# A change to a kernel

A Trainium2 kernel in raw Bass. Each change is traced through the code before it is run; then its result is given, and at the end why.

## The inputs

From the reference program:

~~~python
kernel_name = 'mk_conv_seq_d2_conv_nchw128_4f1c5e'
~~~

The reference program's inputs, by name, type and shape:

~~~text
x: float32 [4, 128, 64, 64]
L0_conv_norm_w: float32 [128]
L0_conv_norm_b: float32 [128]
L0_conv_qkv_w: float32 [384, 128]
L0_conv_qkv_b: float32 [384]
L0_conv_proj_w: float32 [128, 128]
L0_conv_proj_b: float32 [128]
L1_conv_w1: float32 [128, 128, 3, 3]
L1_conv_g1: float32 [128]
L1_conv_b1: float32 [128]
L1_conv_w_off: float32 [18, 128, 3, 3]
L1_conv_b_off: float32 [18]
L1_conv_w2: float32 [128, 128, 3, 3]
L1_conv_g2: float32 [128]
L1_conv_b2: float32 [128]
~~~

## The kernel

This version passes the check below. Parts that the changes do not touch are left out, as marked.

~~~python
# ... lines 1 to 3 stand in the diff
F32 = mybir.dt.float32
F16 = mybir.dt.float16
I32 = mybir.dt.int32
ALU = mybir.AluOpType
ACT = mybir.ActivationFunctionType
AX = mybir.AxisListType
B, C, HH, WW = 4, 128, 64, 64
N = HH * WW
# ... lines 12 to 23 stand in the diff
TW = 4
GROUPS = B * N // 128
GPI = N // 128
HALF = 16
NHALF = GROUPS // HALF
WR = TW + 2 + 2 * 2
WC = 12
KW = WR * WC
REACH = 2.0
SY = 2 * 6 + 1
SX = 2 * 5 + 1
PASSES = SY * SX
SLOTS = WW // TW + 2
# ... lines 37 to 43 stand in the diff
W_QKV, W_PROJ = 0, 3 * C
W_1 = W_PROJ + C
W_2 = W_1 + TAPS * C
W_OFF = W_2 + TAPS * C
W_MM = W_OFF + TAPS * NOFF
V_NW, V_NB, V_BQ, V_BK, V_BV, V_BP, V_G1, V_B1, V_G2, V_B2 = range(W_MM, W_MM + 10)
W_BOFF = W_MM + 10
W_ALL = W_BOFF + NOFF
K_ID, K_GRP, K_JR = 0, 128, 256
# ... lines 53 to 57 left out
K_ALL = K_CB + 6
GN_STEPS = 9
L1_VAR1, L1_AB1, L1_MAX, L1_FLAG, L1_VAR2, L1_AB2 = 2, 5, 6, 9, 11, 14
FIN = 5
def build(nc, x, weights, consts, out):
    x1_dram = nc.dram_tensor("x1_scratch", [B, C, N], F32, kind="Internal").ap()
# ... lines 64 to 67 left out
    with ctx:
        def sem(name):
            return ctx.enter_context(nc.semaphore(name))
        def sb_in(scope, name, shape, dt):
            return scope.enter_context(nc.sbuf_tensor(name, shape, dt))
        WF = sb_in(ctx, "weights_f32", [128, W_ALL], F32)
        WH = sb_in(ctx, "weights_hi", [128, W_MM], F16)
        WL = sb_in(ctx, "weights_lo", [128, W_MM], F16)
        CN = sb_in(ctx, "constants", [128, K_ALL], F32)
        OW1 = sb_in(ctx, "offset_w_hi_lo", [128, TAPS, 2 * NOFF], F16)
        OW2 = sb_in(ctx, "offset_w_hi_zero", [128, TAPS, 2 * NOFF], F16)
        SM = sb_in(ctx, "small", [128, 64], F32)
        ZT = sb_in(ctx, "zeros_f16", [128, 768], F16)
        CNT = sb_in(ctx, "pass_counts", [1, 6], I32)
        HIGH = sb_in(ctx, "offset_high", [128, GPI, NOFF], F32)
        ident = CN[:, K_ID:K_ID + 128]
        l0 = ExitStack()
        XIN = sb_in(l0, "x_image", [128, N], F32)
        HNh = sb_in(l0, "h_hi", [128, N], F16)
        HNl = sb_in(l0, "h_lo", [128, N], F16)
        Qh = sb_in(l0, "q_hi", [128, N], F16)
# ... lines 89 to 110 stand in the diff
        Y = sb_in(l1, "y1_then_z", [128, B, N], F32)
        OFF = sb_in(l1, "offsets", [128, B * 32, NOFF], F32)
        BS = sb_in(l1, "bn_stats", [128, B * NCH, 6], F32)
# ... lines 114 to 118 left out
        HT = sb_in(l1a, "h1_rows", [128, 4, 512], F32)
        OE = sb_in(l1a, "offset_rows", [128, 2, 512], F32)
        OR = sb_in(l1a, "offset_parts", [128, B * 32, 2 * NOFF], F32)
# ... lines 122 to 124 left out
        HX = sb_in(l1b, "row_hats", [128, 2, HALF, TAPS, WR], F32)
        HY = sb_in(l1b, "col_hats", [128, 2, HALF, TAPS, WC], F32)
        SS = sb_in(l1b, "interp", [128, 2, TAPS, KW], F32)
# ... lines 128 to 136 left out
        PS = ctx.enter_context(nc.psum_tensor("psum", [128, 8, 512], F32))
        s_w = sem("weights_loaded")
        s_k = sem("constants_loaded")
        s_zf = sem("zero_rows_stored")
        s_open = sem("opened")
        s_set = sem("setup_steps")
        s_wh = sem("weights_hi_ready")
        s_ws = sem("weights_ready")
# ... lines 145 to 150 stand in the diff
        s_xs = [sem(f"xt_stored{i}") for i in range(2)]
        s_ld = [sem(f"windows_loaded{i}") for i in range(NBUF)]
        s_fx = [sem(f"final_loaded{i}") for i in range(B)]
        s_fo = sem("final_stored")
# ... lines 155 to 166 stand in the diff
            l1="bn_steps", l1p="bn_rstd", fl="flag_product", fz="z_cleared", fr="final_sum", fa="final_relu")
        s = {k: sem(v) for k, v in names.items()}
        def after(eng, key, count):
            eng.wait_ge(s[key], count + OPEN)
        def stored(eng, slot_sem, n):
            eng.wait_ge(slot_sem, n * 16 + OPEN)
# ... lines 173 to 176 left out
        def _(sp):
            sp.dma_start(WF[:, :], weights).then_inc(s_w, 16)
# ... lines 179 to 209 stand in the diff
                    for y in range(8):
                        slot = (b * IMG_ROWS + (GUARD + 8 * rb + y)) * PITCH + 1
                        dst = bass.AP(xt_dram.tensor, slot * (2 * C), [[2 * C, WW // TW], [SLOTS * 2 * C, TW], [1, 2 * C]])
                        sp.dma_start(dst, XS[64 * (y % 2):64 * (y % 2) + 64, rb % 2, y // 2, :]).then_inc(s_xs[rb % 2], 16)
# ... lines 214 to 221 left out
            with sp.Fori(0, ny) as iy:
                with sp.Fori(0, nx) as ix:
                    with sp.Fori(0, B) as b:
                        for i in range(HH // TW):
# ... lines 226 to 228 left out
                            for a in range(WC // TW):
                                src = bass.AP(xt_dram.tensor, (slot + a) * (2 * C),
# ... lines 231 to 236 left out
            for i in range(4 * B):
                after(sp, "fa", i + 1)
                sp.dma_start(out[i // 4, :, 1024 * (i % 4):1024 * (i % 4) + 1024], FX[:, i, :]).then_inc(s_fo, 16)
            sp.wait_ge(s_fo, 4 * B * 16)
        @block.gpsimd
# ... lines 242 to 270 stand in the diff
                po.memset(t[:, HH + 1, :], 0.0)
                po.memset(t[:, 1:HH + 1, 0:1], 0.0)
                po.memset(t[:, 1:HH + 1, WW + 1:WW + 2], 0.0).then_inc(s_pz, 1)
            after(po, "l1", L1_VAR1)
            po.tensor_tensor(SM[:, 12:13], SM[:, 11:12], SM[:, 0:1], ALU.pow).then_inc(s["l1p"], 1)
# ... lines 276 to 314 left out
            after(po, "l1", L1_VAR2)
            po.tensor_tensor(SM[:, 22:23], SM[:, 21:22], SM[:, 0:1], ALU.pow).then_inc(s["l1p"], 1)
# ... lines 317 to 377 stand in the diff
                               ACT.Copy).then_inc(s["ye"], 1)
            def conv1_image(b, first):
# ... lines 380 to 393 left out
            def h1_staged(m, par):
                after(act, "xt", m + 1)
                act.wait_ge(s_xs[par], (m - par) * 64 + OPEN)
                src = PS[:, 4 + par, :].rearrange("p (t c) -> p t c", c=C)
                act.activation(XS[:, par, :, 0:C], src, ACT.Copy).then_inc(s["xth"], 1)
            def offset_rows(m, par):
                after(act, "of", m + 1)
                after(act, "ot", m - 1)
                for y in range(2):
                    band = slice(256 * y, 256 * y + 256)
                    dst = OE[0:2 * NOFF, par, band].rearrange("p (t r x) -> p t r x", r=TW, x=TW)
                    src = PS[0:2 * NOFF, par, band].rearrange("p (r t x) -> p t r x", r=TW, x=TW)
                    last = act.activation(dst, src, ACT.Copy)
                last.then_inc(s["oe"], 1)
# ... lines 408 to 414 stand in the diff
                    if rb < NCH:
                        after(act, "hp", n - 3)
                        after(act, "xt", n - 3)
                        ys = Y[:, bass.ds(b, 1), 512 * rb:512 * rb + 512].rearrange("p a n -> p (a n)")
                        act.activation(HT[:, rb % 4, :], ys, ACT.Relu, scale=SM[:, 13:14], bias=SM[:, 15:16]).then_inc(s["hA"], 1)
# ... lines 420 to 485 left out
        def _(ve):
            step = [0]
            def link(ins):
                step[0] += 1
                ins.then_inc(s_set, 1)
                ve.wait_ge(s_set, step[0])
# ... lines 492 to 497 stand in the diff
            ve.wait_ge(s_pz, 4)
            oh = WH[:, W_OFF:W_MM].rearrange("p (k o) -> p k o", k=TAPS)
            ol = WL[:, W_OFF:W_MM].rearrange("p (k o) -> p k o", k=TAPS)
# ... lines 501 to 563 stand in the diff
                ins = ve.bn_stats(ST6[:, c, :], XIN[:, 512 * c:512 * c + 512])
                if c == NCH - 1:
                    ins.then_inc(s["gn"], 1)
            def gn_channel(b):
                g0 = b * GN_STEPS
                after(ve, "gn", g0 + 1)
                ve.tensor_copy(SM[:, 40:41], ST6[:, NCH - 1, 1:2])
# ... lines 571 to 580 stand in the diff
                ve.tensor_scalar(SM[:, 7:8], SM[:, 6:7], -1.0, EPS, ALU.mult, ALU.add).then_inc(s["gn"], 1)
            def gn_affine(b):
                g0 = b * GN_STEPS
                after(ve, "rs", b + 1)
                ve.tensor_tensor(SM[:, 16:17], SM[:, 8:9], vec(V_NW), ALU.mult).then_inc(s["gn"], 1)
                after(ve, "gn", g0 + 7)
                ve.tensor_tensor(SM[:, 17:18], SM[:, 9:10], SM[:, 16:17], ALU.mult).then_inc(s["gn"], 1)
                after(ve, "gn", g0 + 8)
                ve.tensor_tensor(SM[:, 18:19], vec(V_NB), SM[:, 17:18], ALU.subtract).then_inc(s["gn"], 1)
                after(ve, "gn", g0 + 9)
            def h_affine(b, c):
                xc = XIN[:, 512 * c:512 * c + 512]
                ve.tensor_scalar(xc, xc, SM[:, 16:17], SM[:, 18:19], ALU.mult, ALU.add).then_inc(s["h32"], 1)
            def h_lo(b, c):
                after(ve, "hh", b * NCH + (c + 1))
                sl = slice(512 * c, 512 * c + 512)
                ve.tensor_tensor(HNl[:, sl], XIN[:, sl], HNh[:, sl], ALU.subtract).then_inc(s["hl"], 1)
# ... lines 598 to 604 stand in the diff
                    h_affine(0, c)
                if c:
                    h_lo(0, c - 1)
            def image(b, more):
                for u in range(3 * NCH):
# ... lines 610 to 630 stand in the diff
                ve.bn_stats(bs, PS[:, bank, :]).then_inc(s["bs"], 1)
            def conv1_image(b, first):
# ... lines 633 to 660 left out
            def offset_finish(b):
                f0 = b * FIN
# ... lines 663 to 669 stand in the diff
                after(ve, "fin", f0 + 2)
                ve.tensor_tensor(od, od, low, ALU.max).then_inc(s["fin"], 1)
# ... lines 672 to 690 left out
                        ve.tensor_tensor(xs[:, :, C:2 * C], src, xs[:, :, 0:C], ALU.subtract).then_inc(s["xe"], 1)
# ... lines 692 to 714 left out
                ve.tensor_tensor(lo, src, hi, ALU.subtract).then_inc(s["tl"], 1)
# ... lines 716 to 763 left out
        def _(pe):
            def three(dst, lh, ll, rh, rl, start, stop):
                pe.matmul(dst, lh, rh, start=start, stop=False)
                pe.matmul(dst, lh, rl, start=False, stop=False)
                return pe.matmul(dst, ll, rh, start=False, stop=stop)
            pe.wait_ge(s_open, 1)
# ... lines 770 to 836 stand in the diff
                        after(pe, "evl", b * (3 * NCH) + (u - 7))
                    cs = slice(512 * c, 512 * c + 512)
                    if kind < 2:
                        w = slice(kind * C, kind * C + C)
                        last = three(PS[:, u % 8, :], WH[:, w], WL[:, w], HNh[:, cs], HNl[:, cs], True, True)
                    else:
                        w = slice(2 * C, 3 * C)
                        for i in range(4):
                            m = slice(512 * c + 128 * i, 512 * c + 128 * i + 128)
# ... lines 846 to 859 stand in the diff
                    after(pe, "ye", b * NCH + (rb - 3))
                    after(pe, "bs", b * NCH + (rb - 3))
                    for k in range(TAPS):
# ... lines 863 to 865 left out
                        last = three(PS[:, rb % 4, :].rearrange("p (r w) -> p r w", w=WW), WH[:, w], WL[:, w], PDh[win], PDl[win], k == 0, k == TAPS - 1)
# ... lines 867 to 869 left out
            def offset_image(b, rbs, first):
                for rb in rbs:
                    n = b * NCH + rb
                    if rb < NCH:
                        after(pe, "hA", n + 1)
                        after(pe, "xe", n - 1)
                        for t in range(4):
                            tt = slice(128 * t, 128 * t + 128)
                            last = pe.transpose(PS[:, 4 + rb % 2, tt], HT[:, rb % 4, tt], ident)
# ... lines 879 to 881 left out
                        dst = PS[0:2 * NOFF, rb % 2, :].rearrange("p (r w) -> p r w", w=WW)
                        for k in range(TAPS):
                            dx, dy = divmod(k, 3)
                            win = (slice(None), slice(8 * rb + dx, 8 * rb + dx + 8), slice(dy, dy + WW))
                            pe.matmul(dst, OW1[:, k, :], PDh[win], start=k == 0, stop=False)
                            last = pe.matmul(dst, OW2[:, k, :], PDl[win], start=False, stop=k == TAPS - 1)
# ... lines 888 to 894 stand in the diff
                        last.then_inc(s["ot"], 1)
            offset_image(0, range(NCH), True)
# ... lines 897 to 931 left out
            with pe.Fori(0, npass) as n:
# ... lines 933 to 946 left out
                half_image(0, range(HALF), True)
                with pe.Fori(1, NHALF) as h:
# ... lines 949 to 988 stand in the diff
    from concourse.bass_utils import run_bass_kernel_spmd as run
    a = {k: np.asarray(v) for k, v in inputs.items()}
    def taps(w):
        return w.reshape(w.shape[0], C, TAPS).transpose(1, 2, 0).reshape(C, -1)
# ... lines 993 to 999 stand in the diff
    consts[:, K_ID:K_ID + 128] = np.eye(128)
    consts[:, K_GRP:K_GRP + 128] = (p[:, None] // NG_SIZE == p[None, :] // NG_SIZE) / NG_SIZE
# ... lines 1002 to 1022 left out
~~~

## The check

Each version is built for the chip and then run in the instruction-level simulator with its race detector on. The run must end, and the outputs must be finite and agree with the reference within bounds. A version can fail by a data race, a semaphore race, a deadlock, NaN or inf, wrong values, a read of memory that it has not written, or a refusal by the build. The simulator fills memory that was never written with NaN and refuses most reads of bytes that still belong to an earlier tile.

## Change 1, to the kernel above

~~~diff
--- before.py
+++ after.py
@@ -1,3 +1,4 @@
+import math
 import concourse.bass as bass
 from concourse import mybir
 from contextlib import ExitStack
@@ -12,12 +13,13 @@
 NG_SIZE = C // 32
 EPS = 1e-5
 NCH = N // 512
-SBQ = 256
-NSB = N // SBQ
-UPS = 8
-GPS = N // 256
-LAG = 3
-PSCALE = 2.0 ** 14
+QT = N // 128
+CH = 1024
+CPT = N // CH
+CPI = QT * CPT
+VW = 132
+EARLY = 8
+PSHIFT = 14.0 * math.log(2.0)
 TAPS = 9
 NOFF = 2 * TAPS
 OPEN = 64
@@ -37,7 +39,7 @@
 PITCH = TW * SLOTS
 GUARD = 64
 IMG_ROWS = HH + 2
-ROWS = 400
+ROWS = 448
 ZREP = ROWS * PITCH * 2 * C // (128 * 768)
 NBUF = 4
 SECT = ((0, 3), (3, 3), (6, 2))
@@ -89,22 +91,25 @@
         Ql = sb_in(l0, "q_lo", [128, N], F16)
         Kh = sb_in(l0, "k_hi", [128, N], F16)
         Kl = sb_in(l0, "k_lo", [128, N], F16)
-        Vh = sb_in(l0, "vT_hi", [128, N], F16)
-        Vl = sb_in(l0, "vT_lo", [128, N], F16)
-        P = sb_in(l0, "probs", [128, 2, 2, N], F32)
-        PTh = sb_in(l0, "probsT_hi", [128, 4, 512], F16)
-        PTl = sb_in(l0, "probsT_lo", [128, 4, 512], F16)
-        Oh = sb_in(l0, "attn_hi", [128, 2, SBQ], F16)
-        Ol = sb_in(l0, "attn_lo", [128, 2, SBQ], F16)
-        XR = sb_in(l0, "x_residual", [128, 2, SBQ], F32)
-        XO = sb_in(l0, "x1_out", [128, 2, SBQ], F32)
-        NM = sb_in(l0, "neg_max", [128, 2, 2, 4], F32)
-        NMF = sb_in(l0, "neg_max_row", [128, 2, 2, 1], F32)
-        LS = sb_in(l0, "chunk_sums", [128, 2, 2, 4], F32)
-        AL = sb_in(l0, "chunk_rescale", [128, 2, 2, 4], F32)
-        BE = sb_in(l0, "chunk_factor", [128, 2, 2, 4], F32)
-        TS = sb_in(l0, "sum_scratch", [128, 2, 2, 6], F32)
-        GATE = sb_in(l0, "pool_gate", [128, 4], F32)
+        Vh = sb_in(l0, "vT_hi", [128, N // 128, VW], F16)
+        Vl = sb_in(l0, "vT_lo", [128, N // 128, 128], F16)
+        P = sb_in(l0, "probs", [128, CPT, CH], F32)
+        PHh = sb_in(l0, "probs_hi", [128, CPT, 512], F16)
+        PHl = sb_in(l0, "probs_lo", [128, CPT, 512], F16)
+        PDTh = sb_in(l0, "probsT_dma_hi", [128, CPT, 4, 128], F16)
+        PDTl = sb_in(l0, "probsT_dma_lo", [128, CPT, 4, 128], F16)
+        PTh = sb_in(l0, "probsT_hi", [128, CPT, 4, 128], F16)
+        PTl = sb_in(l0, "probsT_lo", [128, CPT, 4, 128], F16)
+        ACC = sb_in(l0, "values_sum", [128, 2, VW], F32)
+        ON = sb_in(l0, "attn_rows", [128, 2, 128], F32)
+        RC = sb_in(l0, "sum_inverse", [128, 2, 1], F32)
+        XR = sb_in(l0, "x_residual", [128, 2, 128], F32)
+        XO = sb_in(l0, "x1_out", [128, 2, 128], F32)
+        NM = sb_in(l0, "neg_max", [128, 2, CPT], F32)
+        GATE = sb_in(l0, "pool_gate", [128, 1], F32)
+        NB = sb_in(l0, "exp_bias", [128, 2, CPT], F32)
+        NMF = sb_in(l0, "neg_max_row", [128, 2, 1], F32)
+        AL = sb_in(l0, "chunk_factor", [128, 2, CPT], F32)
         ST6 = sb_in(l0, "gn_stats", [128, NCH, 6], F32)
         l0.close()
         l1 = ExitStack()
@@ -145,6 +150,7 @@
         s_bp = sem("bias_product")
         s_pz = sem("pool_cleared")
         s_x = sem("image_loaded")
+        s_tr = [sem(f"probs_dma_transposed{i}") for i in range(CPT)]
         s_xr = [sem(f"residual_loaded{i}") for i in range(2)]
         s_xo = [sem(f"x1_stored{i}") for i in range(2)]
         s_xc = [sem(f"rows_loaded{i}") for i in range(4)]
@@ -155,12 +161,12 @@
         names = dict(
             gn="gn_steps", gp="gn_product", rs="gn_rstd", h32="h_affine", hh="h_hi_ready", hl="h_lo_ready",
             qkv="qkv_product", evh="qkv_hi_ready", evl="qkv_lo_ready",
-            S="scores", mx="chunk_max", exp="chunk_exp", nm="row_max", al="rescale", bc="sum_steps",
-            be="factor", pp="probs_scaled", T="probs_transposed", hi="probsT_hi_ready", lo="probsT_lo_ready",
-            av="values", oh="attn_hi_ready", ol="attn_lo_ready", pj="projected", x1="x1_ready",
+            S="scores", mx="chunk_max", nb="exp_bias_ready", exp="chunk_exp", nm="row_max", al="factor_ready", ph="probs_hi_ready", pl="probs_lo_ready",
+            T="probs_transposed", hi="probsT_hi_ready", lo="probsT_lo_ready",
+            av="values", oc="values_added", rc="sum_inverse_ready", on="attn_rows_ready", ft="attn_transposed", x1="x1_ready",
             chi="rows_hi_ready", clo="rows_lo_ready", cv="conv1", ye="y1_ready", bs="y1_stats",
             hA="h1_ready", hp="h1_split", of="offset_conv", oe="offset_rows_ready", ot="offset_transposed",
-            oc="offset_copied", xt="h1_transposed", xth="h1T_hi_ready", xe="h1T_ready",
+            ocp="offset_copied", xt="h1_transposed", xth="h1T_hi_ready", xe="h1T_ready",
             hd="distances", hb="distances_abs", hx="hats_ready", pr="interp_ready", fin="offset_steps", sh="pass_shift",
             tt="interp_transposed", th="interpT_hi_ready", tl="interpT_lo_ready", mm="sampled",
             xh="sampled_hi_ready", xl="sampled_lo_ready", c2="conv2", z="z_added", dsh="shift_steps",
@@ -179,31 +185,40 @@
             sp.dma_start(CN[:, :], consts).then_inc(s_k, 16)
             sp.dma_start(XIN[:, :], x[0]).then_inc(s_x, 16)
             sp.wait_ge(s_open, 1)
+            for b in range(B):
+                for t in range(QT):
+                    T_ = b * QT + t
+                    for j in range(CPT):
+                        U = b * CPI + t * CPT + j
+                        sp.wait_ge(s["ph"], U + 1 + OPEN)
+                        sp.wait_ge(s["av"], U - 3 + OPEN)
+                        sp.dma_start_transpose(PDTh[:, j, :, :], PHh[:, j, :]).then_inc(s_tr[j], 16)
+                        sp.wait_ge(s["pl"], U + 1 + OPEN)
+                        sp.dma_start_transpose(PDTl[:, j, :, :], PHl[:, j, :]).then_inc(s_tr[j], 16)
+                        if t == 0 and j == 3 and b + 1 < B:
+                            sp.wait_ge(s["hl"], (b + 1) * NCH + OPEN)
+                            sp.dma_start(XIN[:, :], x[b + 1]).then_inc(s_x, 16)
+                        if j == 0:
+                            sp.wait_ge(s["x1"], T_ - 1 + OPEN)
+                            sp.dma_start(XR[:, t % 2, :], x[b, :, 128 * t:128 * t + 128]).then_inc(s_xr[t % 2], 16)
+                        if j == 3 and t >= 2:
+                            sp.wait_ge(s["x1"], T_ - 1 + OPEN)
+                            sp.dma_start(x1_dram[b, :, 128 * t - 256:128 * t - 128], XO[:, t % 2, :]).then_inc(s_xo[t % 2], 16)
+                for t in (QT - 2, QT - 1):
+                    sp.wait_ge(s["x1"], b * QT + t + 1 + OPEN)
+                    sp.dma_start(x1_dram[b, :, 128 * t:128 * t + 128], XO[:, t % 2, :]).then_inc(s_xo[t % 2], 16)
+            for par in range(2):
+                sp.wait_ge(s_xo[par], B * QT // 2 * 16 + OPEN)
             sp.wait_ge(s_pz, 1)
             zeros = xt_dram.rearrange("(p a b) c -> p a (b c)", p=128, b=3)
-            for i in range(5):
-                zs = slice(i * (ZREP // 5), (i + 1) * (ZREP // 5))
-                sp.dma_start(zeros[:, zs, :], ZT[:, None, :].to_broadcast([128, ZREP // 5, 768])).then_inc(s_zf, 16)
-            def superblocks(b):
-                with sp.Fori(0, NSB // 2) as t:
-                    for par in range(2):
-                        after(sp, "x1", b * NSB + t * 2 + (par - 1))
-                        sp.dma_start(XR[:, par, :], x[b, :, bass.ds(t * (2 * SBQ) + par * SBQ, SBQ)]).then_inc(s_xr[par], 16)
-                    for par in range(2):
-                        after(sp, "x1", b * NSB + t * 2 + (par + 1))
-                        sp.dma_start(x1_dram[b, :, bass.ds(t * (2 * SBQ) + par * SBQ, SBQ)], XO[:, par, :]).then_inc(s_xo[par], 16)
-            with sp.Fori(0, B - 1) as b:
-                after(sp, "hl", (b + 1) * NCH)
-                sp.dma_start(XIN[:, :], x[b + 1]).then_inc(s_x, 16)
-                superblocks(b)
-            superblocks(B - 1)
-            for par in range(2):
-                stored(sp, s_xo[par], B * NSB // 2)
             with sp.Fori(0, B) as b:
                 for rb in range(NCH):
                     after(sp, "clo", b * NCH + (rb - 3))
                     sp.dma_start(XC[:, rb % 4, :], x1_dram[b, :, 512 * rb:512 * rb + 512]).then_inc(s_xc[rb % 4], 16)
-            sp.wait_ge(s_zf, 16 * 5)
+                    if rb < 7:
+                        zs = bass.ds(b * (ZREP // 4) + rb * (ZREP // 28), ZREP // 28)
+                        sp.dma_start(zeros[:, zs, :], ZT[:, None, :].to_broadcast([128, ZREP // 28, 768])).then_inc(s_zf, 16)
+            sp.wait_ge(s_zf, 16 * 28)
             with sp.Fori(0, B) as b:
                 for rb in range(NCH):
                     after(sp, "xe", b * NCH + (rb + 1))
@@ -242,29 +257,33 @@
         def _(po):
             for k in s:
                 po.sem_inc(s[k], OPEN)
-            for k in s_xo + s_xs:
+            for k in s_xo + s_xs + s_tr:
                 po.sem_inc(k, OPEN)
             po.sem_inc(s_open, 1)
             po.memset(ZT[:, :], 0.0).then_inc(s_pz, 1)
             po.memset(OW2[:, :, :], 0.0).then_inc(s_pz, 1)
             po.memset(SM[:, 0:1], -0.5).then_inc(s_pz, 1)
             po.memset(SM[:, 1:2], 1.0).then_inc(s_pz, 1)
-            po.wait_ge(s_pz, 4)
-            with po.Fori(0, B) as b:
+            po.memset(Vh[:, :, 128:129], 1.0).then_inc(s_pz, 1)
+            po.wait_ge(s_pz, 5)
+            after(po, "gn", 6)
+            po.tensor_tensor(SM[:, 8:9], SM[:, 7:8], SM[:, 0:1], ALU.pow).then_inc(s["rs"], 1)
+            def unit(b, t, par, j, scores, late2, late4, final):
+                if scores:
+                    U = b * CPI + t * CPT + j
+                    after(po, "exp", U + 1)
+                    po.wait_ge(s_tr[j], (b * QT + t) * 32 + OPEN)
+                    po.tensor_tensor(GATE[:, 0:1], SM[:, 0:1], SM[:, 1:2], ALU.mult)
+                    po.tensor_scalar(PHh[:, j, :], P[:, j, 0:512], 1.0, None, ALU.mult).then_inc(s["ph"], 1)
+                    after(po, "ph", U + 1)
+                    po.tensor_tensor(PHl[:, j, :], P[:, j, 0:512], PHh[:, j, :], ALU.subtract).then_inc(s["pl"], 1)
+            def rstd(b):
                 after(po, "gn", b * GN_STEPS + 6)
                 po.tensor_tensor(SM[:, 8:9], SM[:, 7:8], SM[:, 0:1], ALU.pow).then_inc(s["rs"], 1)
-                with po.Fori(0, NSB // 2) as t:
-                    for par in range(2):
-                        for i in range(2):
-                            v = b * (2 * NSB) + t * 4 + (2 * par + i)
-                            after(po, "pp", v * 4)
-                            after(po, "be", v + 1)
-                            po.tensor_tensor(GATE[:, 0:4], BE[:, par, i, :], BE[:, par, i, :], ALU.mult)
-                            for j in range(4):
-                                pj = P[:, par, i, 1024 * j:1024 * j + 1024]
-                                po.tensor_scalar(pj, pj, BE[:, par, i, j:j + 1], PSCALE, ALU.mult, ALU.mult).then_inc(s["pp"], 1)
-            after(po, "x1", B * NSB)
-            after(po, "pj", B * NSB)
+            with po.Fori(0, B - 1) as b:
+                schedule(po, b, unit, next_norm(True, rstd=lambda: rstd(b + 1)))
+            schedule(po, B - 1, unit, next_norm(False))
+            after(po, "x1", B * QT)
             po.memset(OE[:, :, :], 0.0)
             for t in (PDh, PDl):
                 po.memset(t[:, 0, :], 0.0)
@@ -317,61 +336,54 @@
         @block.scalar
         def _(act):
             act.wait_ge(s_open, 1)
-            act.wait_ge(s_set, 1)
+            act.wait_ge(s_set, 2)
             act.activation(WH[:, :], WF[:, 0:W_MM], ACT.Copy).then_inc(s_wh, 1)
-            def unit(b, sb, par, k, older, scores, late, values):
-                if late:
-                    par_, sb_ = (par, sb) if k else (1 - par, sb - 1)
-                    i, j = divmod((k - 1) % UPS, 4)
-                    U = b * (NSB * UPS) + sb * UPS + (k - 1)
-                    after(act, "mx", U + 1)
-                    after(act, "T", b * (NSB * GPS) + sb_ * GPS + (4 * j + 4 - 2 * GPS))
+            def unit(b, t, par, j, scores, late2, late4, final):
+                U = b * CPI + t * CPT + j
+                T_ = b * QT + t
+                if final and j == 0:
+                    after(act, "rc", T_ - 1)
+                    after(act, "ft", T_ - 3)
+                    act.activation(ON[:, par, :], ACC[:, par, 0:128], ACT.Copy, scale=RC[:, par, :]).then_inc(s["on"], 1)
+                if late2:
+                    after(act, "T", U - 1)
+                    after(act, "av", U - 5)
+                    act.activation(PTh[:, (j + 2) % 4, :, :].rearrange("p m q -> p (m q)"), PS[:, 4 + j % 2, :],
+                                   ACT.Copy).then_inc(s["hi"], 1)
+                if scores:
+                    after(act, "nb", U + 1)
+                    after(act, "T", U - 3)
+                    after(act, "pl", U - 3)
                     sc = PS[:, 2 * (j % 2):2 * (j % 2) + 2, :].rearrange("p a n -> p (a n)")
-                    act.activation(P[:, par_, i, 1024 * j:1024 * j + 1024], sc, ACT.Exp, bias=NM[:, par_, i, j:j + 1],
-                                   accum_out=LS[:, par_, i, j:j + 1]).then_inc(s["exp"], 1)
+                    act.activation(P[:, j, :], sc, ACT.Exp, bias=NB[:, par, j:j + 1]).then_inc(s["exp"], 1)
                     if j == 3:
-                        V = b * (2 * NSB) + sb_ * 2 + i
-                        after(act, "nm", V + 1)
-                        act.activation(AL[:, par_, i, :], NM[:, par_, i, :], ACT.Exp, scale=-1.0,
-                                       bias=NMF[:, par_, i, :]).then_inc(s["al"], 1)
-                if values is not None:
-                    back, g0 = values
-                    for g in (g0, g0 + 1):
-                        G = b * (NSB * GPS) + (sb - back) * GPS + g
-                        after(act, "T", G + 1)
-                        after(act, "av", G - 3)
-                        act.activation(PTh[:, g % 4, :], PS[:, 4 + g % 2, :], ACT.Copy).then_inc(s["hi"], 1)
-                    if g0 == 2 and older is not None:
-                        attn_out(b, sb - 2, par)
-            def attn_out(b, sb, par):
-                after(act, "av", b * (NSB * GPS) + sb * GPS + GPS)
-                act.activation(Oh[:, par, :], PS[:, 6 + par, 0:SBQ], ACT.Copy, scale=1.0 / PSCALE).then_inc(s["oh"], 1)
+                        after(act, "nm", T_ + 1)
+                        after(act, "oc", U - 7)
+                        act.activation(AL[:, par, :], NM[:, par, :], ACT.Exp, scale=-1.0, bias=NMF[:, par, :]).then_inc(s["al"], 1)
             def h_hi(b, c):
                 if c == 0:
-                    after(act, "qkv", b * 3 * NCH)
+                    after(act, "qkv", b * (3 * NCH))
                 after(act, "h32", b * NCH + (c + 1))
                 act.activation(HNh[:, 512 * c:512 * c + 512], XIN[:, 512 * c:512 * c + 512], ACT.Copy).then_inc(s["hh"], 1)
             for c in range(NCH):
                 h_hi(0, c)
             def image(b, more):
-                after(act, "av", b * NSB * GPS)
+                after(act, "av", b * CPI)
                 for u in range(3 * NCH):
                     c, kind = divmod(u, 3)
                     after(act, "qkv", b * (3 * NCH) + (u + 1))
-                    dst = (Qh, Kh, Vh)[kind][:, 512 * c:512 * c + 512]
                     if kind == 2:
-                        act.activation(dst, PS[:, u % 8, :], ACT.Copy).then_inc(s["evh"], 1)
+                        act.activation(Vh[:, 4 * c:4 * c + 4, 0:128], PS[:, u % 8, :].rearrange("p (m o) -> p m o", m=4), ACT.Copy).then_inc(s["evh"], 1)
                     else:
+                        dst = (Qh, Kh)[kind][:, 512 * c:512 * c + 512]
                         bias = SM[:, 2:3] if kind == 0 else vec(V_BK)
                         act.activation(dst, PS[:, u % 8, :], ACT.Identity, bias=bias).then_inc(s["evh"], 1)
                 schedule(act, b, unit, next_norm(more, hi=lambda c: h_hi(b + 1, c)))
-                attn_out(b, NSB - 1, (NSB - 1) % 2)
             with act.Fori(0, B - 1) as b:
                 image(b, True)
             image(B - 1, False)
-            after(act, "x1", B * NSB)
-            after(act, "pj", B * NSB)
-            act.wait_ge(s_pz, 6)
+            after(act, "x1", B * QT)
+            act.wait_ge(s_pz, 7)
             def conv1_out(m, bank):
                 after(act, "cv", m + 1)
                 act.activation(Y[:, :, :].rearrange("p b n -> p (b n)")[:, bass.ds(m * 512, 512)], PS[:, bank, :],
@@ -408,7 +420,7 @@
             def offset_pixels(m, par):
                 after(act, "ot", m + 1)
                 src = PS[:, 2 + par, :].rearrange("p (t k) -> p t k", t=4)[:, :, 0:2 * NOFF]
-                act.activation(OR[:, bass.ds(m * 4, 4), :], src, ACT.Copy).then_inc(s["oc"], 1)
+                act.activation(OR[:, bass.ds(m * 4, 4), :], src, ACT.Copy).then_inc(s["ocp"], 1)
             def offset_image(b, rbs, first):
                 for rb in rbs:
                     n = b * NCH + rb
@@ -492,6 +504,8 @@
             ve.wait_ge(s_open, 1)
             ve.wait_ge(s_w, 16)
             link(ve.tensor_scalar(WF[:, 0:C], WF[:, 0:C], float(C) ** -0.5, None, ALU.mult))
+            ve.wait_ge(s_bp, 2)
+            link(ve.tensor_copy(WF[:, 2 * C:3 * C], PS[:, 6, 0:C]))
             link(ve.tensor_scalar(SM[:, 2:3], vec(V_BQ), float(C) ** -0.5, None, ALU.mult))
             ve.wait_ge(s_wh, 1)
             link(ve.tensor_tensor(WL[:, :], WF[:, 0:W_MM], WH[:, :], ALU.subtract))
@@ -501,63 +515,53 @@
             link(ve.tensor_copy(OW1[:, :, 0:NOFF], oh))
             link(ve.tensor_copy(OW1[:, :, NOFF:2 * NOFF], ol))
             link(ve.tensor_copy(OW2[:, :, 0:NOFF], oh))
-            ve.wait_ge(s_bp, 1)
             ve.wait_ge(s_k, 16)
             boff = WF[:, W_BOFF:W_BOFF + NOFF][:, None, :].to_broadcast([128, GPI, NOFF])
             low = CN[:, K_LO:K_SH].rearrange("p (q k) -> p q k", q=GPI)
             link(ve.tensor_scalar(HIGH[:, :, :], low, float(HH + 1), None, ALU.add))
             ve.tensor_tensor(SM[:, 3:4], PS[:, 7, 0:1], vec(V_BP), ALU.add).then_inc(s_ws, 1)
             ve.wait_ge(s_ws, 1)
-            def beta(b, sb, par, i):
-                V = b * (2 * NSB) + sb * 2 + i
-                after(ve, "al", V + 1)
-                t = TS[:, par, i, :]
-                ve.tensor_tensor(t[:, 0:4], AL[:, par, i, :], LS[:, par, i, :], ALU.mult).then_inc(s["bc"], 1)
-                after(ve, "bc", V * 3 + 1)
-                ve.reduce_sum(t[:, 4:5], t[:, 0:4], AX.X).then_inc(s["bc"], 1)
-                after(ve, "bc", V * 3 + 2)
-                ve.reciprocal(t[:, 5:6], t[:, 4:5]).then_inc(s["bc"], 1)
-                after(ve, "bc", V * 3 + 3)
-                ve.tensor_scalar(BE[:, par, i, :], AL[:, par, i, :], t[:, 5:6], None, ALU.mult).then_inc(s["be"], 1)
-            def attn_out(b, sb, par):
-                after(ve, "oh", b * NSB + sb + 1)
-                ve.scalar_tensor_tensor(Ol[:, par, :], PS[:, 6 + par, 0:SBQ], 1.0 / PSCALE, Oh[:, par, :],
-                                        ALU.mult, ALU.subtract).then_inc(s["ol"], 1)
-            def x1_out(b, sb, half_sb, par):
-                after(ve, "pj", b * NSB + sb + 1)
-                ve.wait_ge(s_xr[par], (b * (NSB // 2) + half_sb + 1) * 16)
-                stored(ve, s_xo[par], b * (NSB // 2) + half_sb)
-                ve.scalar_tensor_tensor(XO[:, par, :], PS[:, 6 + par, SBQ:2 * SBQ], SM[:, 3:4], XR[:, par, :],
+            def unit(b, t, par, j, scores, late2, late4, final):
+                U = b * CPI + t * CPT + j
+                T_ = b * QT + t
+                if scores:
+                    after(ve, "S", U + 1)
+                    sc = PS[:, 2 * (j % 2):2 * (j % 2) + 2, :].rearrange("p a n -> p (a n)")
+                    ve.tensor_reduce(NM[:, par, j:j + 1], sc, AX.X, ALU.max, negate=True).then_inc(s["mx"], 1)
+                    after(ve, "mx", U + 1)
+                    ve.tensor_scalar(NB[:, par, j:j + 1], NM[:, par, j:j + 1], PSHIFT, None, ALU.add).then_inc(s["nb"], 1)
+                    if j == 3:
+                        ve.tensor_reduce(NMF[:, par, :], NM[:, par, :], AX.X, ALU.min).then_inc(s["nm"], 1)
+                if late2:
+                    after(ve, "hi", U - 1)
+                    k = (j + 2) % 4
+                    ve.tensor_tensor(PTl[:, k, :, :].rearrange("p m q -> p (m q)"), PS[:, 4 + j % 2, :],
+                                     PTh[:, k, :, :].rearrange("p m q -> p (m q)"), ALU.subtract).then_inc(s["lo"], 1)
+                if late4:
+                    values_add(b, U - 4, T_ - 1, 1 - par, j)
+                if final and j == 1:
+                    x1_out(T_ - 2, b, t, par)
+            def values_add(b, U, T_, par, j):
+                after(ve, "av", U + 1)
+                acc = ACC[:, par, 0:129]
+                src = PS[:, 6 + j % 2, 0:129]
+                if j == 0:
+                    after(ve, "al", T_ + 1)
+                    after(ve, "on", T_ - 1)
+                    ve.tensor_scalar(acc, src, AL[:, par, 0:1], None, ALU.mult).then_inc(s["oc"], 1)
+                else:
+                    after(ve, "oc", U)
+                    ve.scalar_tensor_tensor(acc, src, AL[:, par, j:j + 1], acc, ALU.mult, ALU.add).then_inc(s["oc"], 1)
+                if j == 3:
+                    after(ve, "oc", U + 1)
+                    ve.reciprocal(RC[:, par, :], ACC[:, par, 128:129]).then_inc(s["rc"], 1)
+            def x1_out(T_, b, t, par):
+                after(ve, "ft", T_ + 1)
+                ve.wait_ge(s_xr[par], (T_ - par) * 8 + 16)
+                stored_half = (T_ - par) * 8 + OPEN
+                ve.wait_ge(s_xo[par], stored_half)
+                ve.scalar_tensor_tensor(XO[:, par, :], PS[:, 4, 0:128], SM[:, 3:4], XR[:, par, :],
                                         ALU.add, ALU.add).then_inc(s["x1"], 1)
-            def unit(b, sb, par, k, older, scores, late, values):
-                if scores:
-                    i, j = divmod(k, 4)
-                    U = b * (NSB * UPS) + sb * UPS + k
-                    after(ve, "S", U + 1)
-                    sc = PS[:, 2 * (k % 2):2 * (k % 2) + 2, :].rearrange("p a n -> p (a n)")
-                    ve.tensor_reduce(NM[:, par, i, j:j + 1], sc, AX.X, ALU.max, negate=True).then_inc(s["mx"], 1)
-                    if j == 3:
-                        after(ve, "mx", U + 1)
-                        ve.tensor_reduce(NMF[:, par, i, :], NM[:, par, i, :], AX.X, ALU.min).then_inc(s["nm"], 1)
-                if values is not None:
-                    back, g0 = values
-                    for g in (g0, g0 + 1):
-                        G = b * (NSB * GPS) + (sb - back) * GPS + g
-                        after(ve, "hi", G + 1)
-                        ve.tensor_tensor(PTl[:, g % 4, :], PS[:, 4 + g % 2, :], PTh[:, g % 4, :], ALU.subtract).then_inc(s["lo"], 1)
-                        if g == g0:
-                            row_factors(b, sb, par, k, late)
-                    if g0 == 2 and older is not None:
-                        attn_out(b, sb - 2, par)
-                    if g0 == 8 and older is not None:
-                        x1_out(b, sb - 2, older, par)
-                else:
-                    row_factors(b, sb, par, k, late)
-            def row_factors(b, sb, par, k, late):
-                if late and k == 4:
-                    beta(b, sb, par, 0)
-                elif late and k == 0:
-                    beta(b, sb - 1, 1 - par, 1)
             def gn_stats(b, c):
                 if c == 0:
                     ve.wait_ge(s_x, b * 16 + 16)
@@ -571,10 +575,10 @@
                 ve.bn_aggr(SM[:, 4:6], ST6[:, :, :].rearrange("p a b -> p (a b)")).then_inc(s["gn"], 1)
                 after(ve, "gn", g0 + 2)
                 ve.scalar_tensor_tensor(SM[:, 5:6], SM[:, 4:5], SM[:, 4:5], SM[:, 5:6], ALU.mult, ALU.add).then_inc(s["gn"], 1)
-            def gn_group(b):
+            def gn_group(b, gbank):
                 g0 = b * GN_STEPS
                 after(ve, "gp", b + 1)
-                ve.tensor_copy(SM[:, 9:11], PS[:, 0, 0:2]).then_inc(s["gn"], 1)
+                ve.tensor_copy(SM[:, 9:11], PS[:, gbank, 0:2]).then_inc(s["gn"], 1)
                 after(ve, "gn", g0 + 4)
                 ve.scalar_tensor_tensor(SM[:, 6:7], SM[:, 9:10], SM[:, 9:10], SM[:, 10:11], ALU.mult, ALU.subtract).then_inc(s["gn"], 1)
                 after(ve, "gn", g0 + 5)
@@ -598,7 +602,7 @@
             for c in range(NCH):
                 gn_stats(0, c)
             gn_channel(0)
-            gn_group(0)
+            gn_group(0, 0)
             gn_affine(0)
             for c in range(NCH + 1):
                 if c < NCH:
@@ -610,21 +614,20 @@
                     c, kind = divmod(u, 3)
                     sl = slice(512 * c, 512 * c + 512)
                     after(ve, "evh", b * (3 * NCH) + (u + 1))
-                    hi, lo = ((Qh, Ql), (Kh, Kl), (Vh, Vl))[kind]
                     if kind == 2:
-                        ve.tensor_tensor(lo[:, sl], PS[:, u % 8, :], hi[:, sl], ALU.subtract).then_inc(s["evl"], 1)
+                        ve.tensor_tensor(Vl[:, 4 * c:4 * c + 4, :], PS[:, u % 8, :].rearrange("p (m o) -> p m o", m=4),
+                                         Vh[:, 4 * c:4 * c + 4, 0:128], ALU.subtract).then_inc(s["evl"], 1)
                     else:
+                        hi, lo = ((Qh, Ql), (Kh, Kl))[kind]
                         bias = SM[:, 2:3] if kind == 0 else vec(V_BK)
                         ve.scalar_tensor_tensor(lo[:, sl], PS[:, u % 8, :], bias, hi[:, sl], ALU.add, ALU.subtract).then_inc(s["evl"], 1)
                 schedule(ve, b, unit, next_norm(more, stats=lambda c: gn_stats(b + 1, c), channel=lambda: gn_channel(b + 1),
-                                                group=lambda: gn_group(b + 1), affine=lambda: gn_affine(b + 1),
+                                                group=lambda: gn_group(b + 1, 4), affine=lambda: gn_affine(b + 1),
                                                 h32=lambda c: h_affine(b + 1, c), lo=lambda c: h_lo(b + 1, c)))
-                attn_out(b, NSB - 1, (NSB - 1) % 2)
-                x1_out(b, NSB - 1, NSB // 2 - 1, (NSB - 1) % 2)
             with ve.Fori(0, B - 1) as b:
                 image(b, True)
             image(B - 1, False)
-            ve.wait_ge(s_pz, 6)
+            ve.wait_ge(s_pz, 7)
             def conv1_stats(m, bank):
                 after(ve, "ye", m + 1)
                 bs = BS[:, bass.ds(m, 1), :].rearrange("p a n -> p (a n)")
@@ -663,7 +666,7 @@
                 od = OFF[:, bass.ds(b * GPI, GPI), :]
                 oa = OR[:, bass.ds(b * GPI, GPI), 0:NOFF]
                 ob = OR[:, bass.ds(b * GPI, GPI), NOFF:2 * NOFF]
-                after(ve, "oc", b * NCH + NCH)
+                after(ve, "ocp", b * NCH + NCH)
                 ve.tensor_tensor(od, oa, ob, ALU.add).then_inc(s["fin"], 1)
                 after(ve, "fin", f0 + 1)
                 ve.tensor_tensor(od, od, boff, ALU.add).then_inc(s["fin"], 1)
@@ -770,67 +773,65 @@
             pe.wait_ge(s_w, 16)
             pe.wait_ge(s_k, 16)
             pe.matmul(PS[:, 7, 0:1], WF[:, W_PROJ:W_PROJ + C], vec(V_BV), start=True, stop=True).then_inc(s_bp, 1)
+            pe.matmul(PS[:, 6, 0:C], WF[:, 2 * C:3 * C], WF[:, W_PROJ:W_PROJ + C], start=True, stop=True).then_inc(s_bp, 1)
             pe.wait_ge(s_ws, 1)
-            def project(b, sb, par):
-                after(pe, "ol", b * NSB + sb + 1)
-                wp = slice(W_PROJ, W_PROJ + C)
-                three(PS[:, 6 + par, SBQ:2 * SBQ], WH[:, wp], WL[:, wp], Oh[:, par, :], Ol[:, par, :], True, True).then_inc(s["pj"], 1)
-            def values(b, sb, par, g):
-                G = b * (NSB * GPS) + sb * GPS + g
-                after(pe, "lo", G + 1)
-                if g == 0:
-                    after(pe, "x1", b * NSB + sb - 1)
-                for mm in range(2):
-                    m = slice(256 * g + 128 * mm, 256 * g + 128 * mm + 128)
-                    r = slice(256 * mm, 256 * mm + 256)
-                    last = three(PS[:, 6 + par, 0:SBQ], Vh[:, m], Vl[:, m], PTh[:, g % 4, r], PTl[:, g % 4, r],
-                                 g == 0 and mm == 0, g == GPS - 1 and mm == 1)
+            def scores_of(U, t, j):
+                after(pe, "exp", U - 1)
+                qs = bass.ds(t * 128, 128)
+                for e in range(2):
+                    ks = slice(CH * j + 512 * e, CH * j + 512 * e + 512)
+                    last = three(PS[:, 2 * (j % 2) + e, :], Qh[:, qs], Ql[:, qs], Kh[:, ks], Kl[:, ks], True, True)
+                last.then_inc(s["S"], 1)
+            def transposes(U, j, bank):
+                after(pe, "exp", U + 1)
+                after(pe, "lo", U - 1)
+                for m in range(4):
+                    last = pe.transpose(PS[:, bank, 128 * m:128 * m + 128], P[:, j, 512 + 128 * m:512 + 128 * m + 128], ident)
+                last.then_inc(s["T"], 1)
+            def values(U, T_, j):
+                pe.wait_ge(s_tr[j], T_ * 32 + (32 + OPEN))
+                after(pe, "oc", U - 1)
+                for m in range(8):
+                    if m == 4:
+                        after(pe, "lo", U + 1)
+                    th, tl = (PDTh, PDTl) if m < 4 else (PTh, PTl)
+                    th, tl = th[:, j, m % 4, :], tl[:, j, m % 4, :]
+                    v = 8 * j + m
+                    dst = PS[:, 6 + j % 2, 0:129]
+                    pe.matmul(dst, th, Vh[:, v, 0:129], start=m == 0, stop=False)
+                    pe.matmul(dst[:, 0:128], th, Vl[:, v, :], start=False, stop=False)
+                    last = pe.matmul(dst, tl, Vh[:, v, 0:129], start=False, stop=m == 7)
                 last.then_inc(s["av"], 1)
-            def transposes(b, sb, par, g):
-                G = b * (NSB * GPS) + sb * GPS + g
-                if g % 4 == 0:
-                    after(pe, "pp", b * (NSB * UPS) + sb * UPS + (4 + g // 4 + 1))
-                after(pe, "lo", G - 1)
-                for mm in range(2):
-                    for i in range(2):
-                        m = 256 * g + 128 * mm
-                        last = pe.transpose(PS[:, 4 + g % 2, 256 * mm + 128 * i:256 * mm + 128 * i + 128],
-                                            P[:, par, i, m:m + 128], ident)
-                last.then_inc(s["T"], 1)
-            def unit(b, sb, par, k, older, scores, late, vals):
+            def unit(b, t, par, j, scores, late2, late4, final):
+                U = b * CPI + t * CPT + j
+                T_ = b * QT + t
                 if scores:
-                    i, j = divmod(k, 4)
-                    U = b * (NSB * UPS) + sb * UPS + k
-                    after(pe, "exp", U - 1)
-                    qs = bass.ds(sb * SBQ + 128 * i, 128)
-                    for e in range(2):
-                        dst = PS[:, 2 * (k % 2) + e, :]
-                        ks = slice(1024 * j + 512 * e, 1024 * j + 512 * e + 512)
-                        last = three(dst, Qh[:, qs], Ql[:, qs], Kh[:, ks], Kl[:, ks], True, True)
-                    last.then_inc(s["S"], 1)
-                if vals is not None:
-                    back, g0 = vals
-                    for g in (g0, g0 + 1):
-                        transposes(b, sb - back, (par + back) % 2, g)
-                    if g0 or older is not None:
-                        behind, g1 = (back, g0 - 2) if g0 else (back + 1, GPS - 2)
-                        for g in (g1, g1 + 1):
-                            values(b, sb - behind, (par + behind) % 2, g)
-                    if g0 == 6 and older is not None:
-                        project(b, sb - 2, par)
-            def group_means(b):
-                after(pe, "exp", b * NSB * UPS)
+                    scores_of(U, t, j)
+                if late2:
+                    if j == 2:
+                        after(pe, "x1", T_ - 1)
+                    transposes(U - 2, (j + 2) % 4, 4 + j % 2)
+                if late4:
+                    values(U - 4, T_ - 1, j)
+                if final and j == 1:
+                    after(pe, "on", T_ - 1)
+                    after(pe, "lo", U - 2)
+                    pe.transpose(PS[:, 4, 0:128], ON[:, par, :], ident).then_inc(s["ft"], 1)
+            def group_means(b, bank):
                 after(pe, "gn", b * GN_STEPS + 3)
-                pe.matmul(PS[:, 0, 0:2], CN[:, K_GRP:K_GRP + 128], SM[:, 4:6], start=True, stop=True).then_inc(s["gp"], 1)
-            group_means(0)
+                pe.matmul(PS[:, bank, 0:2], CN[:, K_GRP:K_GRP + 128], SM[:, 4:6], start=True, stop=True).then_inc(s["gp"], 1)
+            def next_means(b):
+                after(pe, "x1", b * QT - (QT - 1))
+                group_means(b, 4)
+            group_means(0, 0)
             def image(b, more):
                 after(pe, "gn", b * GN_STEPS + 4)
                 for u in range(3 * NCH):
                     c, kind = divmod(u, 3)
+                    if u == 0:
+                        after(pe, "exp", b * CPI)
                     if u == 4:
-                        after(pe, "lo", b * NSB * GPS)
-                    if u == 6:
-                        after(pe, "x1", b * NSB)
+                        after(pe, "x1", b * QT)
                     if kind == 0:
                         after(pe, "hl", b * NCH + (c + 1))
                     if u >= 8:
@@ -846,14 +847,11 @@
                             last = three(PS[:, u % 8, 128 * i:128 * i + 128], HNh[:, m], HNl[:, m], WH[:, w], WL[:, w], True, True)
                     last.then_inc(s["qkv"], 1)
                 after(pe, "evl", (b + 1) * (3 * NCH))
-                schedule(pe, b, unit, next_norm(more, means=lambda: group_means(b + 1)))
-                for g in (GPS - 2, GPS - 1):
-                    values(b, NSB - 1, (NSB - 1) % 2, g)
-                project(b, NSB - 1, (NSB - 1) % 2)
+                schedule(pe, b, unit, next_norm(more, means=lambda: next_means(b + 1)))
             with pe.Fori(0, B - 1) as b:
                 image(b, True)
             image(B - 1, False)
-            after(pe, "x1", B * NSB)
+            after(pe, "x1", B * QT)
             with pe.Fori(0, B) as b:
                 for rb in range(NCH):
                     after(pe, "clo", b * NCH + min(rb + 2, NCH))
@@ -888,7 +886,7 @@
                         last.then_inc(s["of"], 1)
                     if rb >= 2 or not first:
                         after(pe, "oe", n - 1)
-                        after(pe, "oc", n - 3)
+                        after(pe, "ocp", n - 3)
                         for t in range(4):
                             tt = slice(128 * t, 128 * t + 128)
                             last = pe.transpose(PS[:, 2 + rb % 2, tt], OE[:, rb % 2, tt], ident)
@@ -949,40 +947,41 @@
                     half_image(h, range(HALF), False)
                 half_image(NHALF - 1, range(HALF, HALF + 2), False)
 def next_norm(more, **steps):
-    def at(static, k):
+    def at(t, j):
         if not more:
             return
-        if static == 1 and k >= LAG and "stats" in steps:
-            for c in range((k - LAG) * NCH // (UPS - LAG), (k - LAG + 1) * NCH // (UPS - LAG)):
-                steps["stats"](c)
-        when = {1: "channel", 2: "means", 3: "group", 4: "affine"}
-        if static == NSB and when.get(k) in steps:
+        k = t * CPT + j
+        if 4 <= k < 4 + NCH and "stats" in steps:
+            steps["stats"](k - 4)
+        when = {4 + NCH: "channel", 7 + NCH: "means", 8 + NCH: "group", 9 + NCH: "rstd"}
+        if when.get(k) in steps:
             steps[when[k]]()
-        u = k if static == NSB else UPS + k if static == NSB + 1 else -1
-        for name, first in (("h32", 5), ("hi", 6), ("lo", 7)):
-            if 0 <= 2 * (u - first) < NCH and name in steps:
-                for c in (2 * (u - first), 2 * (u - first) + 1):
-                    steps[name](c)
+        if k == 10 + NCH and "affine" in steps:
+            steps["affine"]()
+        for name, first in (("h32", 11), ("hi", 12), ("lo", 12)):
+            c, odd = divmod(k - NCH - first, 1)
+            if 0 <= c < NCH and name in steps:
+                steps[name](c)
     return at
 def schedule(eng, b, unit, extra):
-    def step(sb, par, older, static=None):
-        for k in range(UPS):
-            back = 1 if k >= LAG else 2
-            g0 = 2 * ((k - LAG) % UPS)
-            has = static is None or 0 <= static - back < NSB
-            scores = static is None or static < NSB
-            late = static is None or 0 < static * UPS + k <= NSB * UPS
-            if scores or has or late:
-                unit(b, sb, par, k, older, scores, late, (back, g0) if has else None)
+    def tile(t, par, static):
+        for j in range(CPT):
+            n = None if static is None else static * CPT + j
+            scores = n is None or n < CPI
+            late2 = n is None or 0 <= n - 2 < CPI
+            late4 = n is None or 0 <= n - 4 < CPI
+            final = static is None or 2 <= static < QT + 2
+            if scores or late2 or late4 or (final and j < 2):
+                unit(b, t, par, j, scores, late2, late4, final)
             if static is not None:
-                extra(static, k)
-    step(0, 0, None, 0)
-    step(1, 1, None, 1)
-    with eng.Fori(0, NSB // 2 - 1) as t:
+                extra(static, j)
+    for t in range(EARLY):
+        tile(t, t % 2, t)
+    with eng.Fori(EARLY // 2, QT // 2) as i:
         for par in range(2):
-            step(t * 2 + (2 + par), par, t)
-    step(NSB, 0, NSB // 2 - 1, NSB)
-    step(NSB + 1, 1, NSB // 2 - 1, NSB + 1)
+            tile(i * 2 + par, par, None)
+    for t in (QT, QT + 1):
+        tile(t, t % 2, t)
 def kernel(**inputs):
     import numpy as np
     import concourse.bacc as bacc
@@ -993,7 +992,7 @@
     cols = [a["L0_conv_norm_w"], a["L0_conv_norm_b"], *a["L0_conv_qkv_b"].reshape(3, C), a["L0_conv_proj_b"],
             a["L1_conv_g1"], a["L1_conv_b1"], a["L1_conv_g2"], a["L1_conv_b2"]]
     weights = np.concatenate(
-        [a["L0_conv_qkv_w"].T, a["L0_conv_proj_w"].T, taps(a["L1_conv_w1"]), taps(a["L1_conv_w2"]), taps(a["L1_conv_w_off"]),
+        [a["L0_conv_qkv_w"][0:2 * C].T, a["L0_conv_qkv_w"][2 * C:3 * C], a["L0_conv_proj_w"].T, taps(a["L1_conv_w1"]), taps(a["L1_conv_w2"]), taps(a["L1_conv_w_off"]),
          np.stack(cols, axis=1), np.broadcast_to(a["L1_conv_b_off"][None, :], (C, NOFF))], axis=1)
     p = np.arange(128)
     consts = np.zeros((128, K_ALL), np.float32)
~~~

### Trace

1. Hunks in order.
   - Constants: attention becomes 32 query tiles (`QT`) of 4 key chunks (`CPT`), so `CPI`=128; `ROWS` 448.
   - l0 tensors: new Vh/Vl, P, PH, PDT, PT, ACC, ON, RC, NB.
   - Semaphores: `s_tr[4]` added, the names list redone, `oc` reused with `ocp` for the offset copy.
   - SP: DMA transposes, XR/XO traffic, 28 zero stores.
   - Pool: `Vh` ones column, hi/lo split, `rstd`, `s_pz` totals 7.
   - Scalar: exp, PT copies, `AL`, `ON`.
   - Vector: max, `NB`, `PTl`, `values_add`, `x1_out`; group means read from `gbank`; value/projection weights fused through PSUM bank 6.
   - PE: scores in banks 0-3, transposes in 4/5, values in 6/7, final transpose and next image's group means in bank 4.
   - Schedule: `next_norm` and `schedule` rewritten.
   - Host: V weights left untransposed.

2. Weights. `PS[:, 6, 0:C]` = Wv-rows^T @ projT, which is the fused [cin, out] matrix. Vector waits `s_bp` 2 and copies it to `WF[:, 2C:3C]` as link 2; Scalar waits `s_set` 2 before making `WH`. The bias read of bank 7 also follows `s_bp` 2, so removing the separate wait loses nothing.

3. Space and zero stores. P falls from 64 KiB to 16 KiB, while PH, PDT and PT add 24 KiB against 8 KiB of old PT, so l0 shrinks. `ZREP` = 448·72·256/98304 = 84; 84/28 = 3, and b·21 + rb·3 with rb<7 covers 0..83. 4·66+128 = 392 image and guard rows fit in 448.

4. `s_pz`. Five memsets precede `po.wait_ge(s_pz, 5)`, and two more give 7; both printed late waits say 7. Vector's retained 4 still covers `OW2`. The ones column reaches PE through `ph`, SP and `s_tr`.

5. DMA transposes. Each unit adds 32 to `s_tr[j]`. PE waits `T_*32 + 32 + OPEN`, and Pool rewrites `PHh` only after `(b*QT+t)*32 + OPEN`. Only full totals are waited for, which the Trainium skill requires where transfers share a count. All are on SP, hence one transposing stream. `av` U-3 guards PDT reuse from unit U-4. `XR` for tile T_ waits `x1` T_-1; `x1_out` for tile 2 wants `s_xr[0]` at 32 and `s_xo[0]` at 16+OPEN, both reached.

6. Softmax arithmetic. `NM` = -max, `NB` adds 14 ln 2, so the peak is 16384, inside fp16. `AL` = exp(max_j - max). Column 128 of the values sums the same hi+lo probabilities, and its reciprocal cancels the scale. `values_add` at j=0 waits `al` and `on` before replacing ACC; later chunks wait `oc` U. Banks 6/7: `values(U)` waits `oc` U-1, which means unit U-2 has been read.

7. Bank 4 in the ordinary schedule. Transposes of unit U wait `lo` U-1, so unit U-2 in the same bank is done. At j=1 the final transpose waits `lo` U-2, covering the j=0 transposes of unit U-3. At j=2, `after(pe, "x1", T_ - 1)` protects that final result. These hold for t=2: U=9, unit 6 occupies bank 4, `lo` 7 is waited.

8. Does the next image's `group_means(b, 4)` have the same protection? Take image 0, `more` true. `when` puts channel at k=12, means at k=15, group at k=16, and `extra` runs after `unit`.
   - PE at k=14 (t=3, j=2): `transposes(12, 0, 4)` fills bank 4.
   - PE at k=15 (j=3): scores(15) waits `exp` 14; `transposes(13, 1, 5)` waits `exp` 14 and `lo` 12; `values(11)` waits `lo` 12, `oc` 10 and `s_tr[3]`. Then `next_means(1)` waits `x1` 32-31 = 1 and `gn` 9+3 = 12, and writes `PS[:, 4, 0:2]`.
   - Bank 4 still holds unit 12. Its readers are Scalar's `PTh` copy and Vector's `PTl` subtract, both at their k=14 step; finishing them gives `lo` 13.

9. Is there an indirect wait that covers `lo` 13?
   - `exp` 14 counts unit 13, issued on Scalar at k=13, before the k=14 copy of unit 12.
   - `gn` 12 comes from `gn_channel(1)` at Vector's k=12.
   - `x1` 1 is tile 0's, raised at t=2.
   - `oc` 10, and `s_tr[3]` for tile 2, are earlier still.
   None covers it. The matmul overwrites columns 0:2 of bank 4 with nothing ordering it after those reads. The Trainium skill on PSUM says the hardware neither arbitrates nor stalls such a pair in one bank and quadrant.

10. Do the group means survive until they are read? PE at k=16 (t=4, j=0) issues `transposes(14, 2, 4)`, again bank 4, waiting only `exp` 15 and `lo` 13. Vector at k=16 first runs its unit: `after(ve, "hi", U - 1)` with U=16 needs `hi` 15, which needs `T` 15, so those transposes have finished. Only then does `extra` call `gn_group(1, 4)` and copy `PS[:, 4, 0:2]`. It therefore reads overwritten data, not the group means, on every schedule. The statistics of image 1 are wrong, and the subtraction giving the variance may go negative, so that `pow` could give NaN.

11. After that read, `transposes(16, 0, 4)` at k=18 waits `exp` 17 and `lo` 15. Vector gives `lo` 15 and `nb` 17 inside its k=16 unit, before the copy, so this write is unordered with Vector's bank-4 read too: a second race.

12. Remaining places. `rstd` at k=17 and `affine` at k=18 are matched by `gn`/`rs` counts; h32 runs at k=19..26 and hi/lo at 20..27, all below 32 from `EARLY`=8. At the drain, k≥128 triggers nothing. QKV at the next image waits `exp`, `x1` and `evl`, which cover banks 0-7. `XIN` reload waits `hl`.

13. Weighing. The unordered bank-4 write at k=15 is met first, during image 0, and does not depend on arithmetic. Corrupted means are certain but show only later, in image 1. With the race detector on, the forecast is a data race on PSUM bank 4 between the group-means matmul and the readers of unit 12.

Verdict before the run: it fails with a data race (chance of passing: 5 in 100).

### Result

The version failed with a data race.

~~~text
PsumBankConflict: PSUM bank conflict (core 0): PE WRITE(psum) and the earlier Activation READ(psum) both use PSUM bank 4, partitions 0-31, and nothing orders them: the earlier instruction is Activation instruction #65 and engine PE is only synchronized with Activation instructions through #64.
Prior Instruction I-6470 : ACT Activation wait:S[values]>=R[Activation_tmp_6407] out=[dt.float16@probsT_hi_set:[[2048, 128], [1, 512]]] in=[dt.float32@psum_set+2048:[[4096, 128], [1, 512]], 0, 1, 0] func=ActivationFunctionType.Copy  update:S[probsT_hi_ready]++1
Current Instruction I-13696 :  PE Matmult wait:S[gn_steps]>=R[PE_tmp_13693] out=[dt.float32@psum_set+2048:[[4096, 128], [1, 2]]] in=[dt.float32@small_set+4:[[64, 128], [1, 2]], dt.float32@constants_set+128:[[1470, 128], [1, 128]]] start_tensor_calc=True stop_tensor_calc=True tile_size=(128, 128) tile_position=(0, 0)  update:S[gn_product]++1
~~~

## Trying a fix

Steps 8 to 11 found it: I-13696 is `next_means` at k=15 and I-6470, Activation #65, the copy of unit 12 from bank 4. A repair needs bank 4 idle until the copy: k=13 after `x1`. The drain's t=33 `lo` wait, b*128+131, can never be met.

~~~diff
--- before.py
+++ after.py
@@ -816,5 +816,8 @@
                 if final and j == 1:
                     after(pe, "on", T_ - 1)
-                    after(pe, "lo", U - 2)
+                    if late2:
+                        after(pe, "lo", U - 2)
+                    else:
+                        after(pe, "x1", T_ - 2)
                     pe.transpose(PS[:, 4, 0:128], ON[:, par, :], ident).then_inc(s["ft"], 1)
             def group_means(b, bank):
@@ -822,6 +825,7 @@
                 pe.matmul(PS[:, bank, 0:2], CN[:, K_GRP:K_GRP + 128], SM[:, 4:6], start=True, stop=True).then_inc(s["gp"], 1)
             def next_means(b):
-                after(pe, "x1", b * QT - (QT - 1))
+                after(pe, "x1", b * QT - (QT - 2))
                 group_means(b, 4)
+                after(pe, "gn", b * GN_STEPS + 4)
             group_means(0, 0)
             def image(b, more):
@@ -954,7 +958,8 @@
         if 4 <= k < 4 + NCH and "stats" in steps:
             steps["stats"](k - 4)
-        when = {4 + NCH: "channel", 7 + NCH: "means", 8 + NCH: "group", 9 + NCH: "rstd"}
-        if when.get(k) in steps:
-            steps[when[k]]()
+        when = {4 + NCH: ("channel",), 5 + NCH: ("means", "group"), 9 + NCH: ("rstd",)}
+        for name in when.get(k, ()):
+            if name in steps:
+                steps[name]()
         if k == 10 + NCH and "affine" in steps:
             steps["affine"]()
~~~

At k=13 the final transpose has waited for unit 10's `lo`, and `x1` 2 covers its own reader. The added `gn` wait holds unit 12's transposes until Vector has copied the means, which needs nothing from PE's k=14, so no cycle forms. In the drain, `x1` T_-2 replaces the unreachable `lo` count and protects tile 30's result. Left-out lines and the untested transposes, numerics and second phase remain the risk. Chance of passing: 77 in 100.

The patched version passed the check.

The run confirms that the patched version passes the simulator's check; it was not run on a chip. The patch cures the fault and keeps the change's pipeline. It gives up one overlap: PE's scores of unit 14 now wait for the group copy too. The drain hunk was not tested alone. The first cause's "Steps 8 to 11 found it" takes in a false claim: step 11's pair at k=18 is ordered by `x1` 3.

## Why change 1 failed

The message and the Trainium skill on PSUM give the rule: engines sharing a bank and quadrant must be ordered, because the hardware neither arbitrates nor stalls. A chip is exposed to a collision (not run), and the code also makes the group copy read overwritten data.

Before the change, the means went to bank 0 after the image's last scores. `after(pe, "exp", b * NSB * UPS)` covered that bank's readers, and the next image's first product waited for the `gn` count of the copy. Bank 4 is still in use by the pipeline, so it needs both guards written out.

For the drain the rule is that a wait may ask only for a count that can be raised without the waiting engine going on. When units run out, the guard has to cover the bank's real last reader.

The trace in hindsight. The forecast was right, by the true cause; steps 8 and 9 decided it.

Step 9, "are earlier still": `oc` 10 counts unit 9, which Vector adds at its step 13, after `x1` 1 (step 9) and `gn` 12 (step 12), and `s_tr[3]` for tile 2 needs `exp` 12, raised after `x1` 1. Neither follows the copy at step 14, so the conclusion of step 9 holds.

Step 11, "`transposes(16, 0, 4)` at k=18 waits `exp` 17 and `lo` 15": at j=2 it also waits `x1` 3, raised by Vector's step-17 `x1_out`, after the group copy. That pair is ordered. The unordered later writer is the final transpose at step 17, which waits only `on` 3 and `lo` 15.

Step 10's overwritten means follow from the code; no run shows them. The patched version has neither later fault, since PE waits `gn` 4 of that image after the means.

Step 12 checks the drain only for `next_norm` and misses a deadlock in the code: at t=33, j=1 the final transpose waits `lo` 131 of the image (U=133), but an image raises `lo` only 128 times before PE can go on. The patched version waits `x1` T_-2 there instead, which also holds the bank until tile 30's result is read. No run shows this fault alone. The first result settles only the race of step 9.

To carry over. When a side computation borrows a PSUM bank of a software pipeline, list the bank's last readers and its next writer at that exact step, and find a wait covering each, including one that holds the next write until the borrowed result is read. Then recount every wait in the drain, where the units that raise its count have run out.
